# A change to a kernel

A Trainium2 kernel in raw Bass. Each change is traced through the code before it is run; then its result is given, and at the end why.

## The inputs

From the reference program:

~~~python
kernel_name = 'mk_adj_ffn_d2_adj_r2_713ed9'
~~~

The reference program's inputs, by name, type and shape:

~~~text
x: float32 [2048, 128]
adj: int32 [2048, 2048]
L0_gnn_W_gcn: float32 [127, 127]
L0_gnn_W_att: float32 [128, 128]
L0_gnn_a_att: float32 [256, 1]
L0_ffn_weight: float32 [128, 128]
L0_ffn_bias: float32 [128]
L1_gnn_W: float32 [128, 128]
L1_gnn_a: float32 [256, 1]
L1_ffn_Wq_pk: float32 [128, 1024]
L1_ffn_pk_keys: float32 [2, 128, 8, 64]
L1_ffn_Wq: float32 [128, 1024]
L1_ffn_keys_table: float32 [131072, 128]
L1_ffn_values_table: float32 [131072, 128]
L1_ffn_Wo: float32 [1024, 128]
~~~

## The kernel

This version passes the check below. Parts that the changes do not touch are left out, as marked.

~~~python
from contextlib import ExitStack
import concourse.bass as bass
from concourse import mybir
F32 = mybir.dt.float32
BF16 = mybir.dt.bfloat16
I32 = mybir.dt.int32
U32 = mybir.dt.uint32
ALU = mybir.AluOpType
ACT = mybir.ActivationFunctionType
X = mybir.AxisListType.X
P = 128
N = 2048
T = N // P
D = 128
G = 4
GT = T // G
GC = N // G
# ... lines 18 to 26 left out
LOWEST = -3.0e38
# ... lines 28 to 32 left out
ALPHA = 0.2
RING = 4
QUARTERS = 4
QK = TOPK // QUARTERS
AHEAD = 4
# ... lines 38 to 50 stand in the diff
NCAND = sum(n * w for _, n, w in STAIRS)
class Count:
    def __init__(self):
        self.n = 0
    def one(self):
        self.n += 1
        return 1
def build(nc, x_d, adj_d, wg_d, watt_d, aatt_d, wffn_d, bffn_d, wgat_d, agat_d, wpkq_d, pkk_d, table_d, wo_d, out_d):
    with ExitStack() as ctx:
        def sb(name, shape, dt=F32):
            return ctx.enter_context(nc.sbuf_tensor(name, shape, dt))
        def sem(name):
            return ctx.enter_context(nc.semaphore(name))
        ps = ctx.enter_context(nc.psum_tensor("ps", [P, 8, 512], F32))
        xs = sb("xs", [P, T, D])
        aT = sb("aT", [P, N])
        work = sb("work", [P, 5 * N])
# ... lines 68 to 75 stand in the diff
        hB = work[:, 3 * N:4 * N].rearrange("p (t d) -> p t d", t=T)
        s2b = work[:, 4 * N:5 * N]
        xnf, uf, hBf, xsf = work[:, 0:N], work[:, N:2 * N], work[:, 3 * N:4 * N], xs[:, :, :].rearrange("p t d -> p (t d)")
        s2t = s2b.rearrange("p (t d) -> p t d", t=T)
# ... lines 80 to 85 stand in the diff
            return prow[:, s, :] if s < 3 else stagedf[:, s - 3, :]
        kv = work[:, 0:2 * N].rearrange("p (t c) -> p t c", t=T)
        kT = work[:, 2 * N:3 * N]
        prob = work[:, 3 * N:5 * N].rearrange("p (s n) -> p s n", s=2)
        ident = sb("ident", [P, P])
# ... lines 91 to 103 left out
        bffn = sb("bffn", [P, D])
        stats = sb("stats", [P, T, 6])
        mv = sb("mv", [P, T, 2])
        sc = sb("sc", [P, 24, T])
        s1 = sb("s1", [P, T])
# ... lines 109 to 115 stand in the diff
        keyd = sb("keyd", [P, 2 * NKEY])
        wo = sb("wo", [P, D])
        qpk = sb("qpk", [P, P])
        qT = sb("qT", [P, 8, P])
# ... lines 120 to 130 left out
        rows = sb("rows", [P, RING, TOPK], U32)
# ... lines 132 to 138 left out
        fin = sb("fin", [P, 4, D])
# ... lines 140 to 146 left out
        in_w, in_wg, in_adj = sem("in_w"), sem("in_wg"), [sem(f"in_adj{i}") for i in range(3)]
        in_x = [sem(f"in_x{i}") for i in range(G)]
        fold_full, fold_sb, norm_ok = sem("fold_full"), sem("fold_sb"), sem("norm_ok")
        u_full, u_copied, squares_ok, elu_ok = sem("u_full"), sem("u_copied"), sem("squares_ok"), sem("elu_ok")
        s_raw, s2c_ok, factor_ok, bias_ok = sem("s_raw"), sem("s2c_ok"), sem("factor_ok"), sem("bias_ok")
        abs_full, sig_ok = sem("abs_full"), sem("sig_ok")
        const_pool = sem("const_pool")
        wg_zero, const_ok, sign_ok = sem("wg_zero"), sem("const_ok"), sem("sign_ok")
        staged_free, dve_done = sem("staged_free"), sem("dve_done")
        to_act, from_act = sem("to_act"), sem("from_act")
# ... lines 157 to 165 stand in the diff
        qp_full, qp_sb, sim_full, sim_sb, sim_free = sem("qp_full"), sem("qp_sb"), sem("sim_full"), sem("sim_sb"), sem("sim_free")
        best_ready, wexp_ready, rows_full = sem("best_ready"), sem("wexp_ready"), sem("rows_full")
        gathered = [[sem(f"gathered{i}_{q}") for q in range(QUARTERS)] for i in range(RING)]
        slot_free = sem("slot_free")
        kv_full, kt_full, kt_sb = sem("kv_full"), sem("kt_full"), sem("kt_sb")
        s_full, nmax_full, prob_full = sem("s_full"), sem("nmax_full"), sem("prob_full")
        ot_full, ot_sb, proj_full, bank1_free = sem("ot_full"), sem("ot_sb"), sem("proj_full"), sem("bank1_free")
        out_ready, out_done = sem("out_ready"), sem("out_done")
        block = ctx.enter_context(nc.Block())
        @block.sync
        def _(sp):
            x_t = x_d.rearrange("(t p) d -> p t d", p=P)
            for g in range(G):
                sp.dma_start(xs[:, g * GT:(g + 1) * GT, :], x_t[:, g * GT:(g + 1) * GT, :]).then_inc(in_x[g], 16)
# ... lines 180 to 199 left out
            sp.dma_start(o[:, 0:T - 3, :], xs[:, 0:T - 3, :]).then_inc(out_done, 16)
            sp.wait_ge(out_ready, 2)
            sp.dma_start(o[:, T - 3:T, :], xs[:, T - 3:T, :]).then_inc(out_done, 16)
            sp.wait_ge(out_done, 32)
        @block.gpsimd
        def _(pool):
            nc.gpsimd.memset(wg, 0.0).then_inc(wg_zero, 1)
            nc.gpsimd.memset(keyd[:, :], 0.0).then_inc(const_pool, 1)
            nc.gpsimd.memset(ident[:, :], 0.0).then_inc(const_pool, 1)
# ... lines 209 to 211 left out
            nc.gpsimd.affine_select(out=ident[:, :], in_=ident[:, :], compare_op=ALU.not_equal, fill=1.0,
# ... lines 213 to 219 left out
            for g in range(G):
                pool.wait_ge(norm_ok, G + g + 1)
                part = xs[:, g * GT:(g + 1) * GT, :]
# ... lines 223 to 237 left out
        def _(dve):
# ... lines 239 to 266 left out
            def normalize(lo, hi):
                for t in range(lo, hi):
                    ins = v.tensor_scalar(xn[:, t, :], xs[:, t, :], mv[:, t, 0:1], S[2][:, t:t + 1],
# ... lines 270 to 287 left out
            v.tensor_scalar(S[6], S[5], 1.0, None, ALU.subtract).then_inc(dve_done, c.one())
            dve.wait_ge(dve_done, c.n)
            v.scalar_tensor_tensor(S[4], S[5], 1.0, S[6], ALU.add, ALU.mult).then_inc(dve_done, c.one())
# ... lines 291 to 293 left out
            v.tensor_scalar(wabs[:, :], wabs[:, :], LNS_EPS, None, ALU.add).then_inc(prep_sb, 1)
            dve.wait_ge(squares_ok, G)
            v.tensor_scalar(S[3], S[3], NORM2_MIN, None, ALU.max).then_inc(to_act, 1)
            def tangent_squares(g):
                dve.wait_ge(u_full, g + 1)
                v.tensor_copy(s2b[:, g * GC:(g + 1) * GC], ps[:, g, :]).then_inc(u_copied, 1)
                dve.wait_ge(u_copied, g + 1)
                for i in range(GT):
                    t = g * GT + i
                    v.tensor_tensor_reduce(hB[:, t, 1:D], s2t[:, t, 1:D], s2t[:, t, 1:D], 1.0, 0.0,
                                           ALU.mult, ALU.add, S[10][:, t:t + 1]).then_inc(dve_done, c.one())
            tangent_squares(0)
            ask()
            v.tensor_tensor(S[9], S[5], S[8], ALU.add).then_inc(to_act, 1)
            v.reciprocal(S[11], S[7]).then_inc(dve_done, c.one())
# ... lines 309 to 315 left out
            dve.wait_ge(squares_ok, G + 2)
            v.tensor_tensor(S[15], S[14], S[10], ALU.mult).then_inc(dve_done, c.one())
            dve.wait_ge(dve_done, c.n)
            v.tensor_scalar(S[15], S[15], NORM2_MIN, None, ALU.max).then_inc(to_act, 1)
# ... lines 320 to 322 left out
            v.reciprocal(S[20], S[17]).then_inc(dve_done, c.one())
            v.tensor_tensor(S[21], S[18], S[19], ALU.subtract).then_inc(dve_done, c.one())
# ... lines 325 to 329 left out
            v.tensor_tensor(S[12], S[11], S[11], ALU.mult).then_inc(to_act, 1)
# ... lines 331 to 333 left out
            v.reciprocal(S[22], S[22]).then_inc(dve_done, c.one())
            dve.wait_ge(dve_done, c.n)
            v.tensor_tensor(S[23], S[23], S[22], ALU.mult).then_inc(dve_done, c.one())
            ask()
            v.tensor_scalar(S[6], S[1], ARC_MIN, None, ALU.max).then_inc(dve_done, c.one())
            dve.wait_ge(dve_done, c.n)
            v.scalar_tensor_tensor(S[7], S[11], ARC_ROOT, S[6], ALU.max, ALU.add).then_inc(to_act, 1)
# ... lines 341 to 396 stand in the diff
                dve.wait_ge(p_used, ROW_SLOTS[layer])
                dve.sem_inc(p_used, -ROW_SLOTS[layer])
            def early_elu_in(g):
                cols = slice(g * GC, (g + 1) * GC)
                v.tensor_scalar(hT[:, cols], uf[:, cols], 0.0, None, ALU.min).then_inc(to_act, 1)
            def early_elu_out(g):
                cols = slice(g * GC, (g + 1) * GC)
                ask()
                v.scalar_tensor_tensor(uf[:, cols], hT[:, cols], -1.0, uf[:, cols], ALU.add, ALU.max).then_inc(elu_ok, 1)
            def attend_first():
                lag = ROW_SLOTS[0]
# ... lines 408 to 420 stand in the diff
                early_elu_out(3)
# ... lines 422 to 428 stand in the diff
                ask()
                v.scalar_tensor_tensor(part, part, -1.0, u[:, lo:hi, :], ALU.add, ALU.max).then_inc(dve_done, c.one())
                dve.wait_ge(dve_done, c.n)
                v.tensor_tensor(xs[:, lo:hi, :], xs[:, lo:hi, :], part, ALU.add).then_inc(dve_done, c.one())
                dve.wait_ge(dve_done, c.n)
                for t in range(lo, hi):
                    v.bn_stats(stats[:, t, :], xs[:, t, :]).then_inc(dve_done, c.one())
                dve.wait_ge(dve_done, c.n)
                for t in range(lo, hi):
                    v.bn_aggr(mv[:, t, :], stats[:, t, :]).then_inc(dve_done, c.one())
                dve.wait_ge(dve_done, c.n)
                v.tensor_scalar(S[0][:, lo:hi], mv[:, lo:hi, 1], LN_EPS, None, ALU.add).then_inc(to_act, 1)
            def normal(g):
                lo, hi = GROUPS[g]
                var, tmp, r = S[0][:, lo:hi], S[1][:, lo:hi], S[2][:, lo:hi]
                ask()
                v.tensor_tensor(tmp, var, r, ALU.mult).then_inc(dve_done, c.one())
                dve.wait_ge(dve_done, c.n)
                v.tensor_tensor(tmp, tmp, r, ALU.mult).then_inc(dve_done, c.one())
                dve.wait_ge(dve_done, c.n)
                v.tensor_scalar(tmp, tmp, -0.5, 1.5, ALU.mult, ALU.add).then_inc(dve_done, c.one())
# ... lines 450 to 462 stand in the diff
            dve.wait_ge(dve_done, c.n)
            v.tensor_scalar(S[3], S[3], NORM2_MIN, None, ALU.max).then_inc(to_act, 1)
            ask()
            v.tensor_scalar(S[6], S[8], ARC_MIN, None, ALU.max).then_inc(dve_done, c.one())
            dve.wait_ge(dve_done, c.n)
            v.scalar_tensor_tensor(S[13], S[7], ARC_ROOT, S[6], ALU.max, ALU.add).then_inc(to_act, 1)
            v.reciprocal(S[11], S[7]).then_inc(dve_done, c.one())
# ... lines 470 to 473 left out
            for g in range(G):
                four = slice(g * GT, (g + 1) * GT)
                v.tensor_tensor(xn[:, four, :], u[:, four, :],
                                S[15][:, four].unsqueeze(2).to_broadcast([P, GT, D]), ALU.mult).then_inc(to_act, 1)
            for g in range(G):
                four = slice(g * GT, (g + 1) * GT)
                ask()
                v.tensor_scalar(hB[:, four, :], xn[:, four, :], 0.5, 0.5, ALU.mult, ALU.add).then_inc(sig_ok, 1)
                if g >= 2:
                    dve.wait_ge(sig_ok, g + 1)
                    for t in range(g * GT, (g + 1) * GT):
                        v.tensor_tensor_reduce(u[:, t, 1:D], hB[:, t, 1:D], hB[:, t, 1:D], 1.0, 0.0,
                                               ALU.mult, ALU.add, S[3][:, t:t + 1]).then_inc(dve_done, c.one())
            dve.wait_ge(dve_done, c.n)
            dve.wait_ge(squares_ok, 2 * G + 4)
            v.tensor_scalar(S[3], S[3], NORM2_MIN, None, ALU.max).then_inc(to_act, 1)
            ask()
            v.reciprocal(S[20], S[17]).then_inc(dve_done, c.one())
            v.tensor_tensor(S[21], S[18], S[19], ALU.subtract).then_inc(dve_done, c.one())
# ... lines 493 to 497 left out
            v.tensor_tensor(S[12], S[11], S[11], ALU.mult).then_inc(to_act, 1)
            for t in range(T):
                v.scalar_tensor_tensor(xs[:, t, 1:D], hB[:, t, 1:D], S[10][:, t:t + 1], xs[:, t, 1:D],
                                       ALU.mult, ALU.add).then_inc(dve_done, c.one())
            ask()
            v.tensor_tensor(xs[:, :, 0], xs[:, :, 0], S[1], ALU.add).then_inc(dve_done, c.one())
# ... lines 504 to 512 left out
            for g in range(G):
                cols = slice(g * GC, (g + 1) * GC)
                dve.wait_ge(abs_full, g + 1)
                v.tensor_scalar(hT[:, cols], hT[:, cols], LNS_EPS, None, ALU.add).then_inc(abs_ready, 1)
            for g in range(G):
                cols = slice(g * GC, (g + 1) * GC)
# ... lines 519 to 523 left out
                v.tensor_tensor(xsf[:, cols], xsf[:, cols], xnf[:, cols], ALU.add).then_inc(dve_done, c.one())
# ... lines 525 to 528 left out
            for h in range(2):
                lo, hi = h * T // 2, (h + 1) * T // 2
                inverse(lo, hi)
                normalize(lo, hi)
# ... lines 533 to 539 stand in the diff
                s = t % 2
                dve.wait_ge(sim_sb, 1)
                dve.sem_inc(sim_sb, -1)
                dve.sem_inc(sim_free, 1)
                v.max(half[:, 0, 0, 0:8], sim[:, s, 0:NKEY])
                v.max(half[:, 1, 0, 0:8], sim[:, s, NKEY:2 * NKEY]).then_inc(dve_done, c.one())
            def find_replace(t):
                s = t % 2
                for p in range(2):
                    one = sim[:, s, p * NKEY:(p + 1) * NKEY]
                    v.match_replace(simr[:, p, :], half[:, p, 0, 0:8], one, LOWEST)
# ... lines 551 to 557 left out
            def find_rows(t):
                v.tensor_copy(half[:, 0, 1, :], pos[:, 0, :])
                v.tensor_scalar(half[:, 1, 1, :], pos[:, 1, :], float(NKEY), hoff[:, 0:1], ALU.mult, ALU.add)
            def find_pairs(t):
                at = 0
                for i0, n, w in STAIRS:
                    out = cand[:, :, at:at + n * w].rearrange("p c (i j) -> p c i j", i=n)
                    first = half[:, 0, :, i0:i0 + n].unsqueeze(3).to_broadcast([P, 2, n, w])
                    second = half[:, 1, :, 0:w].unsqueeze(2).to_broadcast([P, 2, n, w])
                    v.tensor_tensor(out, first, second, ALU.add)
                    at += n * w
# ... lines 569 to 571 left out
            def find_best_replace(t):
                v.match_replace(candr[:, :], best[:, t % 2, 0:8], cand[:, 0, :], LOWEST)
# ... lines 574 to 582 left out
            def look_up_2(t):
                v.tensor_tensor(pick[:, :, :], bposf[:, :].unsqueeze(2).to_broadcast([P, TOPK, NCAND]),
                                iota_ps.unsqueeze(1).to_broadcast([P, TOPK, NCAND]), ALU.is_equal).then_inc(dve_done, c.one())
            def look_up_3(t):
                v.tensor_tensor(pick[:, :, :], pick[:, :, :],
                                cand_ps.unsqueeze(1).to_broadcast([P, TOPK, NCAND]), ALU.mult).then_inc(dve_done, c.one())
            def look_up_4(t):
                v.tensor_reduce(rowf[:, :], pick[:, :, :], X, ALU.add).then_inc(dve_done, c.one())
            def look_up_5(t):
                v.tensor_copy(rows[:, t % RING, :], rowf[:, :]).then_inc(rows_full, 1)
# ... lines 593 to 598 left out
            def sum_rows(t, k):
                row, w = ring[:, t % RING, k, :], wgt[:, t % 4, k:k + 1]
# ... lines 601 to 627 left out
            def find_halves(t):
                find_start(t)
                if t == 0:
                    v.tensor_copy(iota_ps, iota[:, :])
                settle()
                for f in (find_replace, find_second, find_index):
                    f(t)
                    v.drain()
            def find_all(t):
                for f in (find_rows, find_pairs, find_best, find_best_replace, find_best_second):
                    f(t)
                    v.drain()
                for f in (find_best_index, look_up_1, look_up_2, look_up_3, look_up_4):
                    f(t)
                    settle()
                look_up_5(t)
            def step(h, t, first, last):
# ... lines 645 to 648 left out
                weigh = not (last and t >= T - AHEAD + 1)
# ... lines 650 to 683 left out
                if weigh:
# ... lines 685 to 690 left out
                if weigh:
# ... lines 692 to 712 left out
                dve.sem_inc(slot_free, 1)
# ... lines 714 to 727 left out
                    dve.sem_inc(out_ready, 1)
            def weigh(t):
                weigh_1(t)
                v.drain()
# ... lines 732 to 789 stand in the diff
            normal(4)
            settle()
            dve.sem_inc(dve_done, -c.n)
            c.n = 0
# ... lines 794 to 812 left out
            v.scalar_tensor_tensor(xs[:, T - 1, :], ps[:, 1, P:2 * P], prec[:, 3:4], xs[:, T - 1, :],
                                   ALU.mult, ALU.add).then_inc(out_ready, 1)
        @block.scalar
        def _(act):
# ... lines 817 to 827 left out
            def answer(out, in_, func, scale=1.0):
                act.wait_ge(to_act, 1)
                act.sem_inc(to_act, -1)
                s.activation(out, in_, func, scale=scale).then_inc(from_act, 1)
            def turned(reader):
                for g in range(G):
                    act.wait_ge(tr_full, 1)
                    act.sem_inc(tr_full, -1)
                    s.activation(aT[:, g * GC:(g + 1) * GC], ps[:, g, :], ACT.Copy).then_inc(reader, 1)
            def after_ln(out, ln, scale):
                act.wait_ge(act_ln, 1)
                act.sem_inc(act_ln, -1)
                return s.activation(out, ln, ACT.Exp, scale=scale)
            def root(out, ln, in_, bias=0.0):
# ... lines 842 to 845 left out
            def norm_root(lo, hi):
                act.wait_ge(to_act, 1)
                act.sem_inc(to_act, -1)
                s.activation(S[1][:, lo:hi], S[0][:, lo:hi], ACT.Ln).then_inc(act_ln, 1)
                after_ln(S[2][:, lo:hi], S[1][:, lo:hi], -0.5).then_inc(from_act, 1)
# ... lines 851 to 853 left out
            def sinh_parts(x):
# ... lines 855 to 861 left out
                s.activation(S[19], S[17], ACT.Exp, scale=-1.0).then_inc(from_act, 1)
            def turned(g):
                act.wait_ge(tr_full, 1)
                act.sem_inc(tr_full, -1)
                s.activation(aT[:, g * GC:(g + 1) * GC], ps[:, g, :], ACT.Copy).then_inc(tr_sb, 1)
            def squares(g, of, out, to):
                for i in range(GT):
                    t = g * GT + i
                    ins = s.activation(to[:, t, 1:D], of(t), ACT.Square, accum_out=out[:, t:t + 1])
                ins.then_inc(squares_ok, 1)
            s.preload_act_table_set("natural_log_exp_and_others")
            act.wait_ge(fold_full, 1)
            s.activation(fold[:, 0, :], ps[:, 4, 0:P], ACT.Copy).then_inc(fold_sb, 1)
            act.wait_ge(fold_full, 2)
            s.activation(wga, ps[:, 5, 0:P], ACT.Copy)
            s.activation(work[:, 2 * N + D:2 * N + 3 * D], ps[:, 5, P:3 * P], ACT.Copy).then_inc(fold_sb, 1)
            norm_root(0, T // 2)
            act.wait_ge(fold_full, 3)
            s.activation(w12[:, :, :].rearrange("p l k -> p (l k)"), ps[:, 6, 0:4], ACT.Copy).then_inc(fold_sb, 1)
            norm_root(T // 2, T)
            for g in range(G):
# ... lines 883 to 887 left out
            for g in range(2, G):
# ... lines 889 to 892 left out
            act.wait_ge(to_act, 1)
            act.sem_inc(to_act, -1)
            s.activation(S[1], S[12], ACT.Sqrt, bias=1.0).then_inc(from_act, 1)
# ... lines 896 to 902 left out
            for t in range(T):
                ins = s.activation(hB[:, t, :], ps[:, 4 + t // GT, t % GT * P:(t % GT + 1) * P], ACT.Copy, scale=S[9][:, t:t + 1])
                if t % GT == GT - 1:
                    ins.then_inc(h_sb, 1)
            def attend(layer):
                def turned_probs(n):
# ... lines 909 to 927 stand in the diff
                    if layer == 0:
                        if n in EARLY_ELU_AT:
                            early_exp(EARLY_ELU_AT[n])
                        return
                    if n in ELU_AT:
# ... lines 933 to 938 stand in the diff
                        query_out()
                    if n - 1 in SIM_AT:
# ... lines 941 to 953 stand in the diff
                    if t + 1 < T:
                        probs(t + 1)
                    turned_probs(4 * t + 1)
# ... lines 957 to 966 stand in the diff
            def early_exp(g):
                cols = slice(g * GC, (g + 1) * GC)
                answer(hT[:, cols], hT[:, cols], ACT.Exp)
            def group_out(g):
                lo, hi = GROUPS[g]
                act.wait_ge(tr_full, 1)
                act.sem_inc(tr_full, -1)
                s.activation(aT[:, lo * P:hi * P], ps[:, 7, 0:(hi - lo) * P], ACT.Copy).then_inc(bank7_free, 1)
            def query_out():
                act.wait_ge(qp_full, 1)
                act.sem_inc(qp_full, -1)
                s.activation(qpk[:, :], ps[:, 7, 0:P], ACT.Copy).then_inc(qp_sb, 1)
            def sim_out(t):
                act.wait_ge(sim_full, 1)
                act.sem_inc(sim_full, -1)
                s.activation(sim[:, t % 2, :], ps[:, 7, 2 * P:4 * P], ACT.Copy).then_inc(sim_sb, 1)
                s.activation(qT[:, t % 8, :], ps[:, 7, P:2 * P], ACT.Copy, scale=QSCALE).then_inc(bank7_free, 1)
            def exp_best(t):
                act.wait_ge(best_ready, 1)
                act.sem_inc(best_ready, -1)
                s.activation(wexp[:, t % 2, :], best[:, t % 2, :], ACT.Exp, bias=nbest[:, t % 2:t % 2 + 1],
                             accum_out=wsum[:, t % 2:t % 2 + 1]).then_inc(wexp_ready, 1)
            attend(0)
            for g in range(G):
# ... lines 991 to 997 left out
            for g in range(G):
                four = slice(g * GT, (g + 1) * GT)
                answer(xn[:, four, :], xn[:, four, :], ACT.Tanh, scale=0.5)
# ... lines 1001 to 1005 left out
            root(S[1], S[0], S[12], bias=1.0)
            norm_roots()
            for g in range(G):
                cols = slice(g * GC, (g + 1) * GC)
                act.wait_ge(tr_full, 1)
                act.sem_inc(tr_full, -1)
                s.activation(sgT[:, cols], ps[:, g, :], ACT.Sign)
                s.activation(hT[:, cols], ps[:, g, :], ACT.Abs).then_inc(abs_full, 1)
            for g in range(G):
                act.wait_ge(sgn_full, 1)
                act.sem_inc(sgn_full, -1)
                s.activation(uf[:, g * GC:(g + 1) * GC], ps[:, 4 + g, :], ACT.Sign).then_inc(sgn_sb, 1)
            norm_roots()
# ... lines 1019 to 1031 stand in the diff
                act.wait_ge(qp_full, 1)
                act.sem_inc(qp_full, -1)
                s.activation(qpk[:, :], ps[:, 2, 0:P], ACT.Copy)
                s.activation(qT[:, t % 8, :], ps[:, 2, P:2 * P], ACT.Copy, scale=QSCALE).then_inc(qp_sb, 1)
                act.wait_ge(sim_full, 1)
# ... lines 1037 to 1039 left out
                s.activation(sim[:, t % 2, :], ps[:, 3, 0:2 * P], ACT.Copy).then_inc(sim_sb, 1)
            def softmax(t):
# ... lines 1042 to 1044 left out
                s.activation(prob[:, t % 2, 0:L], ps[:, 4:8, :].rearrange("p b n -> p (b n)")[:, 0:L], ACT.Exp,
                             bias=nmax[:, t % 2:t % 2 + 1], accum_out=psum_row[:, t % 4:t % 4 + 1]).then_inc(prob_full, 1)
            def turned_out(t, parity):
                for b in range(t // 4 + 1):
# ... lines 1049 to 1051 left out
                    s.activation(pts[:, (parity + b) % 2, 0:n * P], ps[:, 2 + (parity + b) % 2, 0:n * P],
                                 ACT.Copy).then_inc(pt_sb, 1)
                act.wait_ge(ot_full, 1)
                act.sem_inc(ot_full, -1)
                s.activation(oT[:, :], ps[:, 1, 0:P], ACT.Copy).then_inc(ot_sb, 1)
            def key_out(t):
                act.wait_ge(kt_full, 1)
                act.sem_inc(kt_full, -1)
                s.activation(kT[:, t * P:(t + 1) * P], ps[:, 2, 0:P], ACT.Copy).then_inc(kt_sb, 1)
# ... lines 1061 to 1087 left out
        def _(pe):
            m = nc.tensor
            def turn(g, passes):
                pe.wait_ge(norm_ok, passes * G + g + 1)
                for i in range(GT):
                    ins = m.transpose(ps[:, g, i * P:(i + 1) * P], xn[:, g * GT + i, :], ident[:, :])
# ... lines 1094 to 1103 left out
            for layer in range(2):
                ins = m.matmul(ps[:, 6, 2 * layer:2 * layer + 2], fold[:, 1 + layer, :], avec[:, layer, :], start=True, stop=True)
            ins.then_inc(fold_full, 1)
            pe.wait_ge(fold_sb, 3)
            def tangent(g):
                pe.wait_ge(tr_sb, 1)
                pe.sem_inc(tr_sb, -1)
                for i in range(GT):
                    t = g * GT + i
                    ins = m.matmul(ps[:, g, i * P:(i + 1) * P], aT[:, t * P:(t + 1) * P], wg, start=True, stop=True)
                ins.then_inc(u_full, 1)
            turn(0, 0)
            for g in range(1, G):
                turn(g, 0)
                tangent(g - 1)
            tangent(G - 1)
            for t in range(T):
                ins = m.matmul(ps[:, 4 + t // GT, t % GT * P:(t % GT + 1) * P], aT[:, t * P:(t + 1) * P], wga, start=True, stop=True)
            ins.then_inc(h_full, 1)
            pe.wait_ge(u_copied, 1)
            for t in range(T):
                ins = m.matmul(ps[:, 0, 2 * t:2 * t + 2], aT[:, t * P:(t + 1) * P], w12[:, 0, :], start=True, stop=True)
            ins.then_inc(s_raw, 1)
            def widen(g):
                for i in range(GT):
                    t = g * GT + i
                    ins = m.matmul(ps[:, WIDE_BANKS[g], i * P:(i + 1) * P], s2c[:, t:t + 1].to_broadcast([P, P]), ident[:, :],
                                   start=True, stop=True)
                ins.then_inc(s2_full, 1)
            def operands_ready():
                pe.wait_ge(h_sb, G)
                pe.sem_inc(h_sb, -G)
                pe.wait_ge(s2_sb, 1)
                pe.sem_inc(s2_sb, -1)
            pe.wait_ge(s2c_ok, 1)
            for g in range(G):
                widen(g)
            operands_ready()
            def attend(layer):
                blocks = [(t, b) for t in range(T) for b in range(T // 4)]
                banks = len(OUT_BANKS[layer])
                def turn_probs(n):
# ... lines 1146 to 1149 left out
                    row = prow_of(layer, t)
                    for i in range(4):
                        j = 4 * b + i
                        ins = m.transpose(ps[:, TURN_BANKS[n % 3], i * P:(i + 1) * P], row[:, j * P:(j + 1) * P], ident[:, :])
                    ins.then_inc(pt_full, 1)
# ... lines 1155 to 1162 stand in the diff
                        j = 4 * b + i
                        ins = m.matmul(ps[:, OUT_BANKS[layer][t % banks], 0:D], ptg[:, n % 3, i * P:(i + 1) * P], hB[:, j, :],
                                       start=(j == 0), stop=(j == T - 1))
                        if b == 1 and i == 0:
                            ins.then_inc(p_used, 1)
                    if b == T // 4 - 1:
                        ins.then_inc(hp_full, 1)
                turn_probs(0)
                turn_probs(1)
                for n in range(len(blocks)):
# ... lines 1173 to 1175 left out
                    if layer == 1:
                        if n in GROUP_AT:
                            group(GROUP_AT[n])
                        if n in QUERY_AT:
# ... lines 1180 to 1187 stand in the diff
                pe.sem_inc(rows_ready, -1)
                if g > 0:
# ... lines 1190 to 1196 stand in the diff
                    pe.wait_ge(head_in, 48)
                    pe.sem_inc(head_in, -48)
                pe.wait_ge(bank7_free, 1)
                pe.sem_inc(bank7_free, -1)
# ... lines 1201 to 1210 left out
            for g in range(G):
# ... lines 1212 to 1214 left out
            for g in range(G):
                pe.wait_ge(abs_ready, 1)
                pe.sem_inc(abs_ready, -1)
                for i in range(GT):
                    t = g * GT + i
                    ins = m.matmul(ps[:, 4 + g, i * P:(i + 1) * P], sgT[:, t * P:(t + 1) * P], wsgn[:, :],
                                   start=True, stop=True)
                for i in range(GT):
                    t = g * GT + i
                    ins = m.matmul(ps[:, g, i * P:(i + 1) * P], hT[:, t * P:(t + 1) * P], wabs[:, :], start=True, stop=True)
                ins.then_inc(sgn_full, 1)
            for g in range(G):
                turn(g, 2)
            for g in range(G):
                pe.wait_ge(tr_sb, 1)
                pe.sem_inc(tr_sb, -1)
                for i in range(GT):
                    t = g * GT + i
                    ins = m.matmul(ps[:, 7, 2 * t:2 * t + 2], aT[:, t * P:(t + 1) * P], w12[:, 1, :], start=True, stop=True)
            ins.then_inc(s_raw, 1)
            def rows_out(g):
                for i in range(GT):
                    t = g * GT + i
                    ins = m.matmul(ps[:, 4 + g, i * P:(i + 1) * P], aT[:, t * P:(t + 1) * P], wgat[:, :], start=True, stop=True)
                ins.then_inc(h_full, 1)
            rows_out(0)
            pe.wait_ge(s2c_ok, 2)
            for g in range(G):
                widen(g)
            for g in range(1, G):
# ... lines 1245 to 1250 stand in the diff
            pe.wait_ge(bank7_free, 1)
            pe.sem_inc(bank7_free, -1)
            def project(t):
                if t == 0:
# ... lines 1255 to 1264 left out
            def turn_keys(t):
                pe.wait_ge(kv_full, 1)
                pe.sem_inc(kv_full, -1)
                m.transpose(ps[:, 2, 0:P], kv[:, t, 0:D], ident[:, :]).then_inc(kt_full, 1)
            def scores(t):
                pe.wait_ge(kt_sb, 1)
                pe.sem_inc(kt_sb, -1)
                for at in range(0, t * P, 512):
                    w = min(512, t * P - at)
                    m.matmul(ps[:, 4 + at // 512, 0:w], qT[:, t % 8, :], kT[:, at:at + w], start=True, stop=True)
                own = ps[:, 4 + t // 4, t * P % 512:t * P % 512 + P]
                m.matmul(own, ident[:, :], causal[:, :], start=True, stop=False)
# ... lines 1277 to 1280 left out
            def values(t, parity):
                last = t // 4
                def turn_probs(b):
                    for j in range(4 * b, min(4 * b + 4, t + 1)):
                        ins = m.transpose(ps[:, 2 + (parity + b) % 2, j % 4 * P:(j % 4 + 1) * P],
                                          prob[:, t % 2, j * P:(j + 1) * P], ident[:, :])
                    ins.then_inc(pt_full, 1)
# ... lines 1288 to 1290 left out
                for b in range(last + 1):
# ... lines 1292 to 1295 left out
                    for j in range(4 * b, min(4 * b + 4, t + 1)):
                        ins = m.matmul(ps[:, 1, 0:P], kv[:, j, D:2 * D], pts[:, (parity + b) % 2, j % 4 * P:(j % 4 + 1) * P],
                                       start=(j == 0), stop=(j == t))
                ins.then_inc(ot_full, 1)
# ... lines 1300 to 1362 left out
~~~

## The check

Each version is built for the chip and then run in the instruction-level simulator with its race detector on. The run must end, and the outputs must be finite and agree with the reference within bounds. A version can fail by a data race, a semaphore race, a deadlock, NaN or inf, wrong values, a read of memory that it has not written, or a refusal by the build. The simulator fills memory that was never written with NaN and refuses most reads of bytes that still belong to an earlier tile.

## Change 1, to the kernel above

~~~diff
--- before.py
+++ after.py
@@ -38,13 +38,14 @@
 ROW_SLOTS = (3, 6)
 OUT_BANKS = ((0, 1, 5, 6), (1, 5, 6))
 TURN_BANKS = (2, 3, 4)
-GROUPS = [(0, 1), (1, 4), (4, 8), (8, 12), (12, 16)]
-GROUP_AT = {13: 0, 23: 1, 43: 2, 58: 3}
-QUERY_AT = {15: 0, 25: 1, 37: 2, 50: 3}
-SIM_AT = {17: 0, 27: 1, 39: 2, 52: 3}
-ELU_AT = {7: 0, 17: 1, 34: 2, 50: 3}
-NORM_AT = {10: 0, 20: 1, 37: 2, 55: 3}
-BEST_AT = {32: 0, 46: 1, 60: 2}
+GROUPS = [(0, 2), (2, 6), (6, 10), (10, 14), (14, 16)]
+GROUP_AT = {24: 0, 44: 1, 56: 2}
+QUERY_AT = {26: 0, 33: 1, 46: 2, 58: 3}
+SIM_AT = {28: 0, 35: 1, 48: 2, 60: 3}
+ELU_AT = {15: 0, 39: 1, 51: 2}
+NORM_AT = {20: 0, 40: 1, 52: 2}
+ROWS_AT = {23: 0, 43: 1, 55: 2}
+BEST_AT = {41: 0, 53: 1, 63: 2}
 EARLY_ELU_AT = {28: 0, 44: 1, 60: 2}
 WIDE_BANKS = (1, 2, 3, 0)
 STAIRS = [(0, 1, 16), (1, 1, 8), (2, 2, 5), (4, 4, 3), (8, 8, 1)]
@@ -68,8 +69,9 @@
         ring = sb("ring", [P, RING, TOPK, 2 * D])
         staged = sb("staged", [P, 3, N], I32)
         prow = sb("prow", [P, 3, N])
-        pts = sb("pts", [P, 2, 512])
-        sgT = sb("sgT", [P, N], BF16)
+        s2w = sb("s2w", [P, N])
+        pts = s2w[:, 0:N // 2].rearrange("p (s n) -> p s n", s=2)
+        sgT = s2w[:, N // 2:N].bitcast(BF16)
         xn = work[:, 0:N].rearrange("p (t d) -> p t d", t=T)
         u = work[:, N:2 * N].rearrange("p (t d) -> p t d", t=T)
         hT = work[:, 2 * N:3 * N]
@@ -80,6 +82,7 @@
         fold = work[:, 2 * N:2 * N + 3 * D].rearrange("p (s d) -> p s d", s=3)
         maskb = ring[:, :, :, :].rearrange("p r k c -> p (r k c)").bitcast(BF16).rearrange("p (t n) -> p t n", t=T)
         ptg = work[:, 0:N].rearrange("p (s n) -> p s n", s=4)
+        normed = ptg[:, 3, :].rearrange("p (t d) -> p t d", t=4)
         stagedf = staged[:, :, :].bitcast(F32)
         def prow_of(layer, t):
             s = t % ROW_SLOTS[layer]
@@ -109,7 +112,7 @@
         mrow = sb("mrow", [P, T])
         mq = sb("mq", [P, T])
         nb = sb("nb", [P, T])
-        mm = sb("mm", [P, T])
+        lift = sb("lift", [P, T])
         rsum = sb("rsum", [P, T])
         rinv = sb("rinv", [P, T])
         wpkq = sb("wpkq", [P, 2 * D])
@@ -157,9 +160,9 @@
         rows_ready, tr_full, tr_sb = sem("rows_ready"), sem("tr_full"), sem("tr_sb")
         prep_sb = sem("prep_sb")
         abs_ready, sgn_full, sgn_sb = sem("abs_ready"), sem("sgn_full"), sem("sgn_sb")
-        t_ready, v_ready, lr_ready = sem("t_ready"), sem("v_ready"), sem("lr_ready")
+        t_ready, wide_full, s2w_ok = sem("t_ready"), sem("wide_full"), sem("s2w_ok")
         p_ready, p_used, pt_full, pt_sb = sem("p_ready"), sem("p_used"), sem("pt_full"), sem("pt_sb")
-        hp_full, hp_free = sem("hp_full"), sem("hp_free")
+        hp_full, hp_free, sums_ok = sem("hp_full"), sem("hp_free"), sem("sums_ok")
         h_full, h_sb, s2_full, s2_sb = sem("h_full"), sem("h_sb"), sem("s2_full"), sem("s2_sb")
         bank7_free, act_ln = sem("bank7_free"), sem("act_ln")
         head_in, head_used, wo_in, wo_used = sem("head_in"), sem("head_used"), sem("wo_in"), sem("wo_used")
@@ -341,56 +344,62 @@
             ask()
             v.tensor_tensor(S[9], S[8], S[23], ALU.mult).then_inc(factor_ok, 1)
             dve.wait_ge(factor_ok, 1)
-            def columns():
+            def columns(layer):
                 for g in range(G):
                     dve.wait_ge(s2_full, 1)
                     dve.sem_inc(s2_full, -1)
+                    if layer == 1:
+                        dve.sem_inc(wide_full, 1)
                     v.tensor_copy(s2b[:, g * GC:(g + 1) * GC], ps[:, WIDE_BANKS[g], :]).then_inc(dve_done, c.one())
                 dve.wait_ge(dve_done, c.n)
+                if layer == 1:
+                    dve.wait_ge(s2w_ok, G)
                 dve.sem_inc(s2_sb, 1)
             v.tensor_tensor(s2c[:, :], sraw[:, :, 1], S[9], ALU.mult).then_inc(s2c_ok, 1)
             v.tensor_tensor(s1[:, :], sraw[:, :, 0], S[9], ALU.mult).then_inc(dve_done, c.one())
-            columns()
+            columns(0)
             def masked(layer, t):
+                col = slice(t, t + 1)
                 if layer == 0:
                     dve.wait_ge(in_adj[t % 3], 16 * (t // 3 + 1))
                     v.tensor_scalar(maskb[:, t, :], staged[:, t % 3, :], 0.0, MASK_FILL, ALU.is_le, ALU.mult).then_inc(dve_done, c.one())
                     dve.wait_ge(dve_done, c.n)
                     dve.sem_inc(staged_free, 1)
-                slots = ROW_SLOTS[layer]
-                if t >= slots:
-                    dve.wait_ge(p_used, 1)
-                    dve.sem_inc(p_used, -1)
-                v.tensor_tensor_reduce(prow_of(layer, t), s2b[:, :], maskb[:, t, :], 1.0, LOWEST,
-                                            ALU.add, ALU.max, mrow[:, t:t + 1]).then_inc(dve_done, c.one())
-                if layer == 1 and t > 0:
-                    leaky(t - 1)
-                dve.wait_ge(dve_done, c.n)
-                col = slice(t, t + 1)
-                if layer == 0:
+                    if t >= ROW_SLOTS[0]:
+                        dve.wait_ge(p_used, 1)
+                        dve.sem_inc(p_used, -1)
+                    v.tensor_tensor_reduce(prow_of(0, t), s2b[:, :], maskb[:, t, :], 1.0, LOWEST,
+                                           ALU.add, ALU.max, mrow[:, t:t + 1]).then_inc(dve_done, c.one())
+                    dve.wait_ge(dve_done, c.n)
                     v.tensor_tensor(mq[:, col], mrow[:, col], s1[:, col], ALU.add).then_inc(dve_done, c.one())
                     dve.wait_ge(dve_done, c.n)
                     v.tensor_tensor(nb[:, col], s1[:, col], mq[:, col], ALU.subtract).then_inc(t_ready, 1)
-                else:
-                    dve.sem_inc(t_ready, 1)
-                    v.tensor_tensor(mq[:, col], mrow[:, col], s1[:, col], ALU.add).then_inc(dve_done, c.one())
-                    dve.wait_ge(dve_done, c.n)
-                    v.scalar_tensor_tensor(mm[:, col], mq[:, col], ALPHA, mq[:, col], ALU.mult, ALU.max).then_inc(dve_done, c.one())
-                    dve.wait_ge(dve_done, c.n)
-                    v.tensor_scalar(nb[:, col], mm[:, col], -1.0, None, ALU.mult).then_inc(dve_done, c.one())
-                    if t % RING == RING - 1:
-                        dve.sem_inc(slot_free, 1)
-            def leaky(t):
-                dve.wait_ge(v_ready, 1)
-                dve.sem_inc(v_ready, -1)
+                    return
+                if t == 0:
+                    lifted(0)
+                at = c.n
+                if t + 1 < T:
+                    lifted(t + 1)
+                dve.wait_ge(dve_done, at)
                 row = prow_of(1, t)
-                v.scalar_tensor_tensor(row, row, ALPHA, row, ALU.mult, ALU.max).then_inc(lr_ready, 1)
-            def collect(layer, t):
+                v.tensor_tensor_reduce(row, row, maskb[:, t, :], 1.0, LOWEST,
+                                       ALU.add, ALU.max, mrow[:, col]).then_inc(dve_done, c.one())
+                dve.wait_ge(dve_done, c.n)
+                v.tensor_scalar(nb[:, col], mrow[:, col], -1.0, None, ALU.mult).then_inc(t_ready, 1)
+                if t % RING == RING - 1:
+                    dve.sem_inc(slot_free, 1)
+            def lifted(t):
+                if t >= ROW_SLOTS[1]:
+                    dve.wait_ge(p_used, 1)
+                    dve.sem_inc(p_used, -1)
+                v.scalar_tensor_tensor(prow_of(1, t), s2w[:, :], lift[:, t:t + 1], s2b[:, :],
+                                       ALU.add, ALU.max).then_inc(dve_done, c.one())
+            def collect(t):
                 dve.wait_ge(hp_full, 1)
                 dve.sem_inc(hp_full, -1)
                 v.reciprocal(rinv[:, t:t + 1], rsum[:, t:t + 1]).then_inc(dve_done, c.one())
                 dve.wait_ge(dve_done, c.n)
-                v.tensor_scalar(u[:, t, :], ps[:, OUT_BANKS[layer][t % len(OUT_BANKS[layer])], 0:D], rinv[:, t:t + 1], None, ALU.mult).then_inc(dve_done, c.one())
+                v.tensor_scalar(u[:, t, :], ps[:, OUT_BANKS[0][t % len(OUT_BANKS[0])], 0:D], rinv[:, t:t + 1], None, ALU.mult).then_inc(dve_done, c.one())
                 dve.wait_ge(dve_done, c.n)
                 dve.sem_inc(hp_free, 1)
             def rows_done(layer):
@@ -408,13 +417,13 @@
                 for t in range(T):
                     masked(0, t)
                     if t >= lag:
-                        collect(0, t - lag)
+                        collect(t - lag)
                     if t >= 6 and t % GT == 2:
                         early_elu_in(t // GT - 1)
                     if t >= 8 and t % GT == 0:
                         early_elu_out(t // GT - 2)
                 for t in range(T - lag, T):
-                    collect(0, t)
+                    collect(t)
                     if t == T - lag:
                         early_elu_out(2)
                 early_elu_in(3)
@@ -422,7 +431,13 @@
                 rows_done(0)
             def elu_in(g):
                 lo, hi = GROUPS[g]
-                v.tensor_scalar(fin[:, 0:hi - lo, :], u[:, lo:hi, :], 0.0, None, ALU.min).then_inc(to_act, 1)
+                part = u[:, lo:hi, :]
+                dve.wait_ge(sums_ok, hi)
+                v.reciprocal(rinv[:, lo:hi], rsum[:, lo:hi]).then_inc(dve_done, c.one())
+                dve.wait_ge(dve_done, c.n)
+                v.tensor_tensor(part, part, rinv[:, lo:hi].unsqueeze(2).to_broadcast([P, hi - lo, D]), ALU.mult).then_inc(dve_done, c.one())
+                dve.wait_ge(dve_done, c.n)
+                v.tensor_scalar(fin[:, 0:hi - lo, :], part, 0.0, None, ALU.min).then_inc(to_act, 1)
             def elu_out(g):
                 lo, hi = GROUPS[g]
                 part = fin[:, 0:hi - lo, :]
@@ -450,13 +465,7 @@
                 dve.wait_ge(dve_done, c.n)
                 v.tensor_tensor(r, r, tmp, ALU.mult).then_inc(dve_done, c.one())
                 dve.wait_ge(dve_done, c.n)
-                for t in range(lo, hi):
-                    ins = v.tensor_scalar(fin[:, t - lo, :], xs[:, t, :], mv[:, t, 0:1], S[2][:, t:t + 1],
-                                          ALU.subtract, ALU.mult)
-                    if t == hi - 1:
-                        ins.then_inc(rows_ready, 1)
-                    else:
-                        ins.then_inc(dve_done, c.one())
+                v.scalar_tensor_tensor(S[3][:, lo:hi], mv[:, lo:hi, 0], -1.0, r, ALU.mult, ALU.mult).then_inc(to_act, 1)
             attend_first()
             dve.wait_ge(squares_ok, 2 * G + 2)
             v.tensor_scalar(S[4], S[3], 1.0, None, ALU.add).then_inc(dve_done, c.one())
@@ -533,7 +542,9 @@
             dve.wait_ge(s_raw, 2)
             v.tensor_copy(s2c[:, :], ps[:, 7, 0:2 * T].rearrange("p (t k) -> p t k", t=T)[:, :, 1]).then_inc(dve_done, c.one())
             v.tensor_copy(s1[:, :], ps[:, 7, 0:2 * T].rearrange("p (t k) -> p t k", t=T)[:, :, 0]).then_inc(s2c_ok, 1)
-            columns()
+            dve.wait_ge(s2c_ok, 2)
+            v.tensor_scalar(lift[:, :], s1[:, :], ALPHA - 1.0, None, ALU.mult).then_inc(dve_done, c.one())
+            columns(1)
             def settle():
                 dve.wait_ge(dve_done, c.n)
             def find_start(t):
@@ -732,58 +743,45 @@
                 weigh_2(t)
             dve.sem_inc(sim_free, 1)
             dve.sem_inc(bank1_free, 1)
-            for t in range(6):
-                masked(1, t)
-            collect(1, 0)
+            masked(1, 0)
+            masked(1, 1)
+            masked(1, 2)
+            masked(1, 3)
+            masked(1, 4)
             elu_in(0)
+            masked(1, 5)
+            elu_out(0)
             masked(1, 6)
-            elu_out(0)
-            collect(1, 1)
+            normal(0)
             masked(1, 7)
-            normal(0)
-            collect(1, 2)
             masked(1, 8)
-            collect(1, 3)
+            find_halves(0)
+            masked(1, 9)
+            find_all(0)
             elu_in(1)
-            masked(1, 9)
+            masked(1, 10)
             elu_out(1)
-            find_halves(0)
+            masked(1, 11)
             normal(1)
-            find_all(0)
-            masked(1, 10)
-            collect(1, 4)
-            collect(1, 5)
-            masked(1, 11)
-            collect(1, 6)
             find_halves(1)
+            masked(1, 12)
             find_all(1)
-            masked(1, 12)
-            collect(1, 7)
+            weigh(0)
             elu_in(2)
             masked(1, 13)
             elu_out(2)
-            collect(1, 8)
-            weigh(0)
             masked(1, 14)
             normal(2)
-            collect(1, 9)
             find_halves(2)
+            masked(1, 15)
             find_all(2)
-            masked(1, 15)
-            leaky(T - 1)
-            collect(1, 10)
-            collect(1, 11)
+            weigh(1)
+            rows_done(1)
             elu_in(3)
-            collect(1, 12)
+            find_halves(3)
             elu_out(3)
-            weigh(1)
-            find_halves(3)
             normal(3)
             find_all(3)
-            collect(1, 13)
-            collect(1, 14)
-            collect(1, 15)
-            rows_done(1)
             elu_in(4)
             weigh(2)
             elu_out(4)
@@ -909,19 +907,10 @@
                     act.wait_ge(pt_full, 1)
                     act.sem_inc(pt_full, -1)
                     s.activation(ptg[:, n % 3, :], ps[:, TURN_BANKS[n % 3], :], ACT.Copy).then_inc(pt_sb, 1)
-                def add_s1(t):
+                def probs(t):
+                    row = prow_of(layer, t)
                     act.wait_ge(t_ready, 1)
                     act.sem_inc(t_ready, -1)
-                    row = prow_of(1, t)
-                    s.activation(row, row, ACT.Identity, bias=s1[:, t:t + 1]).then_inc(v_ready, 1)
-                def probs(t):
-                    row = prow_of(layer, t)
-                    if layer == 0:
-                        act.wait_ge(t_ready, 1)
-                        act.sem_inc(t_ready, -1)
-                    else:
-                        act.wait_ge(lr_ready, 1)
-                        act.sem_inc(lr_ready, -1)
                     s.activation(row, row, ACT.Exp, bias=nb[:, t:t + 1],
                                  accum_out=rsum[:, t:t + 1]).then_inc(p_ready, 1)
                 def beside(n):
@@ -933,6 +922,8 @@
                         elu_exp(ELU_AT[n])
                     if n in NORM_AT:
                         norm_root(*GROUPS[NORM_AT[n]])
+                    if n in ROWS_AT:
+                        rows_in(ROWS_AT[n])
                     if n - 1 in GROUP_AT:
                         group_out(GROUP_AT[n - 1])
                     if n - 1 in QUERY_AT:
@@ -941,13 +932,7 @@
                         sim_out(SIM_AT[n - 1])
                     if n in BEST_AT:
                         exp_best(BEST_AT[n])
-                if layer == 1:
-                    add_s1(0)
-                    add_s1(1)
                 probs(0)
-                if layer == 1:
-                    add_s1(2)
-                    add_s1(3)
                 for t in range(T):
                     turned_probs(4 * t)
                     beside(4 * t)
@@ -957,10 +942,23 @@
                     beside(4 * t + 1)
                     turned_probs(4 * t + 2)
                     beside(4 * t + 2)
-                    if layer == 1 and t + 4 < T:
-                        add_s1(t + 4)
+                    if layer == 1 and t > 0:
+                        summed(t - 1)
                     turned_probs(4 * t + 3)
                     beside(4 * t + 3)
+                if layer == 1:
+                    summed(T - 1)
+            def summed(t):
+                act.wait_ge(hp_full, 1)
+                act.sem_inc(hp_full, -1)
+                s.activation(u[:, t, :], ps[:, OUT_BANKS[1][t % len(OUT_BANKS[1])], 0:D], ACT.Copy).then_inc(sums_ok, 1)
+            def rows_in(g):
+                lo, hi = GROUPS[g]
+                act.wait_ge(to_act, 1)
+                act.sem_inc(to_act, -1)
+                for t in range(lo, hi):
+                    ins = s.activation(normed[:, t - lo, :], xs[:, t, :], ACT.Identity, scale=S[2][:, t:t + 1], bias=S[3][:, t:t + 1])
+                ins.then_inc(rows_ready, 1)
             def elu_exp(g):
                 lo, hi = GROUPS[g]
                 answer(fin[:, 0:hi - lo, :], fin[:, 0:hi - lo, :], ACT.Exp)
@@ -1019,13 +1017,19 @@
             for g in range(G):
                 turned(g)
             for g in range(G):
+                if g == 1:
+                    for w in range(G):
+                        act.wait_ge(wide_full, w + 1)
+                        s.activation(s2w[:, w * GC:(w + 1) * GC], ps[:, WIDE_BANKS[w], :], ACT.Copy, scale=ALPHA).then_inc(s2w_ok, 1)
                 act.wait_ge(h_full, 1)
                 act.sem_inc(h_full, -1)
                 s.activation(hBf[:, g * GC:(g + 1) * GC], ps[:, 4 + g, :], ACT.Copy).then_inc(h_sb, 1)
             attend(1)
-            elu_exp(4)
-            norm_root(*GROUPS[4])
-            group_out(4)
+            for g in (3, 4):
+                elu_exp(g)
+                norm_root(*GROUPS[g])
+                rows_in(g)
+                group_out(g)
             query_out()
             sim_out(AHEAD)
             def project_out(t):
@@ -1155,8 +1159,11 @@
                 def sum_probs(n):
                     t, b = blocks[n]
                     if b == 0 and t >= banks:
-                        pe.wait_ge(hp_free, 1)
-                        pe.sem_inc(hp_free, -1)
+                        if layer == 0:
+                            pe.wait_ge(hp_free, 1)
+                            pe.sem_inc(hp_free, -1)
+                        else:
+                            pe.wait_ge(sums_ok, t - banks + 1)
                     pe.wait_ge(pt_sb, 1)
                     pe.sem_inc(pt_sb, -1)
                     for i in range(4):
@@ -1180,8 +1187,11 @@
                             query(QUERY_AT[n])
                         if n in SIM_AT:
                             similar()
-                pe.wait_ge(hp_free, banks)
-                pe.sem_inc(hp_free, -banks)
+                if layer == 0:
+                    pe.wait_ge(hp_free, banks)
+                    pe.sem_inc(hp_free, -banks)
+                else:
+                    pe.wait_ge(sums_ok, T)
             def group(g):
                 lo, hi = GROUPS[g]
                 pe.wait_ge(rows_ready, 1)
@@ -1190,7 +1200,7 @@
                     pe.wait_ge(bank7_free, 1)
                     pe.sem_inc(bank7_free, -1)
                 for i in range(hi - lo):
-                    ins = m.transpose(ps[:, 7, i * P:(i + 1) * P], fin[:, i, :], ident[:, :])
+                    ins = m.transpose(ps[:, 7, i * P:(i + 1) * P], normed[:, i, :], ident[:, :])
                 ins.then_inc(tr_full, 1)
             def query(t):
                 if t == 0:
@@ -1245,6 +1255,7 @@
                 rows_out(g)
             operands_ready()
             attend(1)
+            group(3)
             group(4)
             query(AHEAD)
             similar()
~~~

### Trace

1. The diff, in order.
 - Tables: GROUPS becomes (0,2),(2,6),(6,10),(10,14),(14,16), the trip tables move, and ROWS_AT is new.
 - `s2w` [P,N] carries `pts` and `sgT`. `normed` is ptg slot 3. `mm` becomes `lift`.
 - Semaphores `wide_full`, `s2w_ok` and `sums_ok` replace or join others.
 - `columns(1)` adds a handshake. Layer 1 `masked` uses `lifted`, and `leaky` and `add_s1` go.
 - `collect` is layer 0 only. ACT `summed` fills u, and `elu_in` divides by rsum.
 - `normal` writes S[3], and ACT `rows_in` writes `normed`.
 - The DVE schedule is new. The ACT tail handles groups 3 and 4. PE waits on `sums_ok`, transposes `normed`, and adds `group(3)`.

2. Space. pts took 2*512*4 = 4096 B and sgT took 2048*2 = 4096 B. `s2w` takes 8192 B, so the sum is unchanged. `lift` equals `mm` in size.

3. Overlay of sgT and s2w. Can ACT overwrite sgT while PE reads it? PE runs the `sgT` matmuls, later `widen` with `s2_full`. DVE waits `s2_full`, then increments `wide_full`, and ACT waits `wide_full, w + 1`. Matmuls complete in program order, as the Trainium skill's TensorE page states, so the sgT reads are finished. `pts` is written only in the last phase, after t_ready of tile 15, which follows `lifted(15)`.

4. Wide banks 1,2,3,0. `dve.sem_inc(wide_full, 1)` stands before DVE's `tensor_copy` of the same bank, so DVE and ACT may both read one bank at once. The PSUM page counts even two reads as a collision on silicon. The bytes are only read, so no value depends on their order, and whether the simulator's detector counts two reads is not settled by printed lines. This stays open as a risk. For the next writer, PE's `operands_ready` waits `s2_sb`, which DVE raises only after its own copies and `s2w_ok, G`. ACT reaches its four copies after h_full 1, from `rows_out(0)`, which precedes `widen`. No cycle there.

5. Arithmetic. lift = (ALPHA-1)*s1, after `dve.wait_ge(s2c_ok, 2)` covers s1. The row is max(ALPHA*s2 + (ALPHA-1)*s1, s2), which is leaky(s1+s2) - s1. A constant per row cancels in softmax. The mask is added next, mrow is its maximum and nb = -mrow. The Exp argument is at most 0. Correct.

6. `masked(1, t)` by hand. At t=0, lifted(0) is issued, at=c.n, then lifted(1) is issued, and `wait_ge(dve_done, at)` covers row 0. At t=7, `at` includes lifted(7) from the prior call. At t=15 there is no further lifted. VectorE is strict FIFO, so a partial count names the earlier instructions. The reduce is waited for before nb and before slot_free.

7. Row slots. lifted(6) is inside masked(5) and takes the first p_used. Lifted rows 6 to 15 take 10, and rows_done takes 6: 16 in all. PE raises p_used at b=1 after `turn_probs(n+2)` issued b=3, so the row's transposes precede it. lifted(15), inside masked(14), needs the tenth, raised at n=37.

8. Does `summed` block PE? summed(t-1) runs after ACT trip 4t+2. It needs PE trip 4t-1. PE at t=3 (n=12) waits sums_ok 1, raised at ACT trip 6; at t=15 (n=60) it waits 13, raised at trip 54 by summed(12). The end waits 16, after summed(15). `sums_ok` is only raised, by ACT, so its thresholds are unambiguous. hp_full was emptied by layer 0's 16 collects before PE passed its hp_free wait.

9. Group 0 order. elu_in(0) needs sums_ok 2 (ACT trip 10), which needs probs(3); masked(4) is already done. elu_exp at 15 needs probs(4). norm_root at 20 needs probs(5), with masked(5) done. rows_in at 23 follows probs(6), and masked(6) precedes normal(0). Group at PE 24, group_out at ACT 25, query 26/27, similar 28, sim_out 29. probs(8) comes before trip 29, and masked(8) precedes find_halves(0).

10. Middle. elu_in(1) needs sums_ok 6, trip 26. elu_exp(1) at 39 lies after probs(10); DVE runs masked(10) before elu_out(1). norm at 40 is before probs(11). rows_in at 43 is after probs(11), and masked(11) precedes normal(1). exp_best(0) at 41 has find_all(0) earlier. elu_in(2) needs 10, trip 42. elu_exp(2) at 51 follows probs(13), given by masked(13) before elu_out(2). norm at 52, then masked(14), then rows_in at 55. exp_best(1) at 53 has find_all(1) earlier, and weigh(1) stands later.

11. Last. rows_done(1) waits for PE n=61. Before it ACT and PE need groups up to 2, sim(3), and probs(15), all supplied. exp_best(2) at 63 has find_all(2) earlier. After that elu_in(3) needs sums_ok 14, trip 58, and ACT's tail takes elu_exp(3), norm_root, rows_in and group_out while PE runs group(3). find_halves(3) takes the sim_sb of trip 61. Then group 4 repeats the sequence.

12. Could rows_in(3) take the increment of elu_in(4)? normal(3) comes earlier on DVE's FIFO, so its increment is first; elu_in(4)'s merely raises the count to 2 and is left for elu_exp(4).

13. Bank 7 tokens. Waits: query0, query1, group1, query2, group2, query3, group3, group4, query4, final. Increments: group_out0, sim_out0, sim_out1, group_out1, sim_out2, group_out2, sim_out3, group_out3, group_out4, sim_out4. They pair if each query waits once, as the printed query line suggests. Query tiles 1 to 4 lie in groups 0 and 1, done at 24 and 44.

14. Sim slots. sim_out(2) at 49 follows exp_best(0) at 41, hence find_halves(0). sim_out(3) at 61 follows exp_best(1) at 53. sim_out(4) follows 63. The body of `similar` is left out.

15. `normed`. ptg trips use n % 3, so slot 3 is free, and four rows of 128 fill its 512 columns. Each rows_in(g+1) follows group_out(g), which waited tr_full from PE's reads. S[3] = -mean*r, and `scale=S[2], bias=S[3]` gives (x-mean)*r. r was waited for before S[3]'s to_act.

16. u and rsum. elu_in waits `sums_ok, hi`, ordered after probs and summed of those tiles. rinv, the product and the min are separated by dve_done waits. fin holds 4 rows, the largest group, and its old readers are DVE and ACT steps already waited for.

17. Weighing. Every wait traced has a supplier ahead of it, and the overlays close. The riskiest access is ACT's new read of the wide banks beside DVE's read. It conflicts with no write, since `dve.wait_ge(s2w_ok, G)` holds s2_sb until ACT has finished. The forecast is a pass, with a bank conflict in step 4 as the chief alternative.

Verdict before the run: it passes the check (chance of passing: 77 in 100).

### Result

The version failed with a data race.

~~~text
PsumBankConflict: PSUM bank conflict (core 0): DVE READ(ps) and the earlier Activation READ(ps) both use PSUM bank 1, partitions 0-31, and nothing orders them: the earlier instruction is Activation instruction #217 and engine DVE is only synchronized with Activation instructions through #215.
Prior Instruction I-6762 : ACT Activation wait:S[wide_full]>=1 out=[dt.float32@s2w_set:[[2048, 128], [1, 512]]] in=[dt.float32@ps_set+512:[[4096, 128], [1, 512]], 0, 0.2, 0] func=ActivationFunctionType.Copy  update:S[s2w_ok]++1
Current Instruction I-1716 : DVE TensorCopy out=[dt.float32@work_set+8192:[[10240, 128], [1, 512]]] in=[dt.float32@ps_set+512:[[4096, 128], [1, 512]]]  update:S[dve_done]++1
~~~

## Trying a fix

Step 4 already found this. The prior instruction is ACT's copy waiting `wide_full` >= 1, #217, reading bank 1; the current one is DVE's TensorCopy of that bank, synchronized only through #215. `dve.sem_inc(wide_full, 1)` must follow the completed copy.

~~~diff
--- before.py
+++ after.py
@@ -349,7 +349,8 @@
                     dve.wait_ge(s2_full, 1)
                     dve.sem_inc(s2_full, -1)
+                    v.tensor_copy(s2b[:, g * GC:(g + 1) * GC], ps[:, WIDE_BANKS[g], :]).then_inc(dve_done, c.one())
                     if layer == 1:
+                        dve.wait_ge(dve_done, c.n)
                         dve.sem_inc(wide_full, 1)
-                    v.tensor_copy(s2b[:, g * GC:(g + 1) * GC], ps[:, WIDE_BANKS[g], :]).then_inc(dve_done, c.one())
                 dve.wait_ge(dve_done, c.n)
                 if layer == 1:
~~~

Each DVE copy now completes before its `wide_full` increment, so ACT reads a wide bank only afterwards, while DVE moves to another bank. `s2w_ok` still holds back `s2_sb` and the next writers. DVE waits only on its own copy, so no cycle arises, and every count stays the same. The remaining risk is a later fault in the new schedule, in `summed` or around left-out lines, that the first stop hid. Chance of passing: 82 in 100.

The patched version passed the check.

The pass confirms that the moved increment clears the reported conflict, for all four wide banks. The patch cures the fault; the patched version was not run on a chip. It gives up the overlap of the two engines' reads of one bank, and in `columns(1)` DVE now waits for each copy before the next. Another place would be `dve.wait_ge(s2w_ok, g + 1)` before the layer 1 copy, with the increment left ahead of that wait; that version was not run.

## Why change 1 failed

The deciding rule is on the Trainium skill's PSUM page: two engines on one bank and quadrant at once collide, reads against reads included. Before the change only DVE read the wide banks in `columns`, so no second reader had to be ordered.

On silicon the kernel would be at fault whenever the two reads overlap. The same page reports a ScalarE read beside a VectorE read raising `PSUM_COLLISION` on 20 of 20 executes.

The trace in hindsight. Step 4 found the exact pair and cited the rule, then set it aside: "The bytes are only read, so no value depends on their order". The PSUM page denies that: colliding readers mostly get wrong data. The step also called the detector's treatment of two reads unsettled. The result settles it, and the page's rule was already reason to forecast a failure.

Step 17 repeated the error: it measured the access only against writes and offered `dve.wait_ge(s2w_ok, G)` as the closing line. That wait protects the banks from PE's next write. It stands after the DVE copies, so it orders none of them against ACT's reads. The patched version keeps that wait where it was and passes because of the moved increment.

The recounts of `p_used` in step 7 (10 plus 6) and of the bank 7 waits and increments in step 13 (10 each) hold as far as the printed lines go.

To carry over. When a change gives a PSUM bank and quadrant a second reader on another engine, look for a wait that puts one engine's read after the other's completion; a signal raised before the first read, or a wait that only guards the next write, does not by itself order the two reads.
